# Retimed early schedule of a fused WKV and FFN kernel: unit, residual and weight-piece slots, start-up order on four engines, and another PSUM bank for the last channel transpose

A Trainium2 kernel in raw Bass, reviewed for correctness before it was run.

## The reference

~~~python
import numpy as np
import jax
import jax.numpy as jnp
def _softmax(x, axis=-1):
    return jax.nn.softmax(x, axis=axis)
def _gelu(x):
    return jax.nn.gelu(x, approximate=True)
def _silu(x):
    return jax.nn.silu(x)
def _sigmoid(x):
    return jax.nn.sigmoid(x)
def _layernorm(x, axis=-1, eps=1e-05):
    m = jnp.mean(x, axis=axis, keepdims=True)
    v = jnp.var(x, axis=axis, keepdims=True)
    return (x - m) / jnp.sqrt(v + eps)
def _scatter_add(tgt, idx, src, axis=0):
    return tgt.at[idx].add(src)
def _segment_sum(src, seg, n):
    return jax.ops.segment_sum(src, seg, n)
kernel_name = 'mk_flamingo_gated_d1_seqx_r2_4f3292'
def setup_inputs(seed: int=0):
    np.random.seed(seed)
    _w = jnp.asarray
    def _rec_inputs():
        import jax
        import jax.numpy as jnp
        _rk = jax.random.key(seed)
        x = 0.0001212 + 1 * jax.random.normal(jax.random.fold_in(_rk, 1), (4, 1024, 1024), jnp.float32)
        _lenS = 1024 - jax.random.randint(jax.random.fold_in(_rk, 7), (4,), 0, max(1, 1024 // 4) + 1, jnp.int32)
        _lenS2 = 1024 - jax.random.randint(jax.random.fold_in(_rk, 8), (4,), 0, max(1, 1024 // 4) + 1, jnp.int32)
        _ctx_2048P = jax.random.normal(jax.random.fold_in(_rk, 11), (4, 16, 1024), jnp.float32)
        _ctx_2048c = jax.random.dirichlet(jax.random.fold_in(_rk, 511), 0.3 * jnp.ones((16,), jnp.float32), (4, 1024))
        _ctx_2048t = jnp.einsum('bsk,bkd->bsd', _ctx_2048c, _ctx_2048P)
        _ctx_2048t = _ctx_2048t * jax.lax.rsqrt(jnp.mean(jnp.square(_ctx_2048t)) + 1e-12) * 0.953939
        ctx_2048 = 0.000173663 + 1.0001 * (_ctx_2048t + 0.3 * jax.random.normal(jax.random.fold_in(_rk, 611), (4, 1024, 1024), jnp.float32))
        _g = jax.random.normal(jax.random.fold_in(_rk, 9001), (2, 1), jnp.float32)
        _g = jnp.sign(_g) * jnp.maximum(jnp.abs(_g), 1.0) + (_g == 0) * 1.0
        g_xattn = _g[0]
        g_ffn = _g[1]
        return (x, ctx_2048, g_xattn, g_ffn)
    x, ctx_2048, g_xattn, g_ffn = _rec_inputs()
    def _L0_xattn_setup():
        import jax, jax.numpy as jnp
        import numpy as np
        B_DIM, T_DIM, C_DIM = (16, 512, 1024)
        def _wkv(w, u, k, v):
            Bn, Tn, Cn = k.shape
            NEG_INF = jnp.float32(-1e+38)
            def step(carry, kv_t):
                p, q, o = carry
                kt, vt = kv_t
                no = jnp.maximum(o, u + kt)
                A = jnp.exp(o - no)
                E = jnp.exp(u + kt - no)
                y = (A * p + E * vt) / (A * q + E)
                no2 = jnp.maximum(w + o, kt)
                A2 = jnp.exp(w + o - no2)
                E2 = jnp.exp(kt - no2)
                return ((A2 * p + E2 * vt, A2 * q + E2, no2), y)
            init = (jnp.zeros((Bn, Cn), k.dtype), jnp.zeros((Bn, Cn), k.dtype), jnp.full((Bn, Cn), NEG_INF, k.dtype))
            kT = jnp.moveaxis(k, 1, 0)
            vT = jnp.moveaxis(v, 1, 0)
            _, yT = jax.lax.scan(step, init, (kT, vT))
            return jnp.moveaxis(yT, 0, 1)
        key = jax.random.key(seed)
        k1, k2, k3, k4 = jax.random.split(key, 4)
        w = -jnp.exp(jax.random.normal(k1, (C_DIM,), jnp.float32))
        u = jax.random.normal(k2, (C_DIM,), jnp.float32)
        k = jax.random.normal(k3, (B_DIM, T_DIM, C_DIM), jnp.float32)
        v = jax.random.normal(k4, (B_DIM, T_DIM, C_DIM), jnp.float32)
        return {'B': B_DIM, 'T': T_DIM, 'C': C_DIM, 'w': w, 'u': u, 'k': k, 'v': v}
    _L0_xattn_all = _L0_xattn_setup()
    _L0_xattn_in = {k: v for k, v in _L0_xattn_all.items() if k in ('w', 'u')}
    del _L0_xattn_all
    def _L0_ffn_setup():
        import jax, jax.numpy as jnp
        import numpy as np
        key = jax.random.key(seed)
        k1, k2, k3, k4, k5 = jax.random.split(key, 5)
        B, L, H, N = (2, 1024, 1024, 4096)
        x = jax.random.normal(k1, (B, L, H), dtype=jnp.float32)
        W0 = jax.random.normal(k2, (N, H), dtype=jnp.float32) * (1.0 / np.sqrt(H))
        bias0 = jax.random.normal(k3, (N,), dtype=jnp.float32) * 0.02
        W1 = jax.random.normal(k4, (H, N), dtype=jnp.float32) * (1.0 / np.sqrt(N))
        bias1 = jax.random.normal(k5, (H,), dtype=jnp.float32) * 0.02
        return {'x': x, 'W0': W0, 'bias0': bias0, 'W1': W1, 'bias1': bias1}
    _L0_ffn_all = _L0_ffn_setup()
    _L0_ffn_in = {k: v for k, v in _L0_ffn_all.items() if k in ('W0', 'bias0', 'W1', 'bias1')}
    del _L0_ffn_all
    return {'x': x, 'ctx_2048': ctx_2048, 'g_xattn': g_xattn, 'g_ffn': g_ffn, 'L0_xattn_w': _L0_xattn_in['w'], 'L0_xattn_u': _L0_xattn_in['u'], 'L0_ffn_W0': _L0_ffn_in['W0'], 'L0_ffn_bias0': _L0_ffn_in['bias0'], 'L0_ffn_W1': _L0_ffn_in['W1'], 'L0_ffn_bias1': _L0_ffn_in['bias1']}
def reference(x, ctx_2048, g_xattn, g_ffn, L0_xattn_w, L0_xattn_u, L0_ffn_W0, L0_ffn_bias0, L0_ffn_W1, L0_ffn_bias1):
    import jax
    import jax.numpy as jnp
    def _L0_xattn_ref(B, T, C, w, u, k, v):
        import jax, jax.numpy as jnp
        import numpy as np
        B_DIM, T_DIM, C_DIM = (16, 512, 1024)
        def _wkv(w, u, k, v):
            Bn, Tn, Cn = k.shape
            NEG_INF = jnp.float32(-1e+38)
            def step(carry, kv_t):
                p, q, o = carry
                kt, vt = kv_t
                no = jnp.maximum(o, u + kt)
                A = jnp.exp(o - no)
                E = jnp.exp(u + kt - no)
                y = (A * p + E * vt) / (A * q + E)
                no2 = jnp.maximum(w + o, kt)
                A2 = jnp.exp(w + o - no2)
                E2 = jnp.exp(kt - no2)
                return ((A2 * p + E2 * vt, A2 * q + E2, no2), y)
            init = (jnp.zeros((Bn, Cn), k.dtype), jnp.zeros((Bn, Cn), k.dtype), jnp.full((Bn, Cn), NEG_INF, k.dtype))
            kT = jnp.moveaxis(k, 1, 0)
            vT = jnp.moveaxis(v, 1, 0)
            _, yT = jax.lax.scan(step, init, (kT, vT))
            return jnp.moveaxis(yT, 0, 1)
        return _wkv(w, u, k, v)
    def _L0_ffn_ref(x, W0, bias0, W1, bias1):
        import jax, jax.numpy as jnp
        import numpy as np
        B, L, H = x.shape
        X = x.reshape(-1, H).astype(jnp.float16)
        D = jnp.dot(X.astype(jnp.float32), W0.T) + bias0
        D = jax.nn.gelu(D, approximate=False).astype(jnp.float16)
        E = jnp.dot(D.astype(jnp.float32), W1.T) + bias1
        return E.astype(jnp.float16).reshape(B, L, H)
    x = x + jnp.tanh(g_xattn[0]) * _L0_xattn_ref(4, 1024, 1024, L0_xattn_w, L0_xattn_u, _layernorm(x, axis=-1), ctx_2048)
    x = x + jnp.tanh(g_ffn[0]) * _L0_ffn_ref(_layernorm(x, axis=-1), L0_ffn_W0, L0_ffn_bias0, L0_ffn_W1, L0_ffn_bias1)
    return x
_drawn_inputs = setup_inputs
def setup_inputs(seed=0):
    import zlib
    import numpy as np
    out = dict(_drawn_inputs(seed))
    spreads = {}
    factors = {'L0_ffn_bias0': 6.154, 'L0_ffn_bias1': 4.195}
    for name, (base, spread) in spreads.items():
        noise = np.random.default_rng([zlib.crc32(name.encode()), seed]).standard_normal(out[name].shape)
        drawn = base * np.exp(spread * noise) if base else spread * noise
        out[name] = jnp.asarray(drawn.astype(out[name].dtype))
    for name, factor in factors.items():
        out[name] = (out[name] * factor).astype(out[name].dtype)
    return out
~~~

## The kernel before

This version passed the check below.

Parts that the change does not touch are left out, as marked.

~~~python
from contextlib import ExitStack
import numpy as np
import concourse.bass as bass
from concourse import mybir
ALU = mybir.AluOpType
ACT = mybir.ActivationFunctionType
F32 = mybir.dt.float32
F16 = mybir.dt.float16
P = 128
B, L, H, N = 4, 1024, 1024, 4096
CB = H // P
TILES = L // P
HALF = 512
HT = HALF // P
UNITS = 2 * CB
NB = N // P
Q = 4
STEPS = NB // Q
GROUPS1 = 2 * NB
GROUPS = GROUPS1 + 2 * CB
SLOTS = 4 * NB
BANKS = 3
RING1, RING2 = 5, 3
EPS = 1e-5
W_SCALE = 1024.0
U_MAX = 88.0
SEED = 1e-30
QUARTER = HALF // 2
FIRST = 3 * CB
LAST = FIRST + (B - 1) * UNITS
def chunk(n):
    ch, c = divmod(n, CB)
    if ch < 2:
        return 0, 0, QUARTER * ch, QUARTER, c
    return (ch - 1) // 2, (ch - 1) % 2, 0, HALF, c
LAG = 25
EARLY = ([(0, nb) for nb in range(LAG)] + [(1, nb) for nb in range(12)] +
         [x for j in range(NB - LAG) for x in ((0, LAG + j), (1, 12 + 2 * j), (1, 13 + 2 * j))] +
         [(1, nb) for nb in range(12 + 2 * (NB - LAG), NB)])
AT = {x: i for i, x in enumerate(EARLY)}
EXTRA = len(EARLY) - NB
UNIT_SLOT = {}
ADD_SLOT = {}
LN1_SLOT = {}
MEAN_SLOT = {}
VAR_AFTER, DEV_AFTER, SCALE_AFTER = 6, 8, 11
KEY_SLOT = {}
SECOND, THIRD = LAG - 3, len(EARLY) - 3
def place_front():
    for i, (k, a) in enumerate(((1, 4), (1, 7), (1, 9), (1, 11), (7, 14), (7, 16), (12, 18), (12, 21))):
        UNIT_SLOT[CB + i], ADD_SLOT[CB + i] = k, a
    for i, (k, a) in enumerate(((31, 35), (32, 40), (36, 44), (40, 48), (45, 53), (49, 56), (52, 58), (56, 60))):
        UNIT_SLOT[2 * CB + i], ADD_SLOT[2 * CB + i] = k, a
    at = EXTRA
    for i, k in enumerate((43, 46, 49, 52, 56, 59, 62, 66, 69, 72, 76, 79, 82, 85, 89, 92)):
        UNIT_SLOT[FIRST + i] = at + k
    for i in range(HT):
        LN1_SLOT[2 * HT + i] = at + 33 + i
        LN1_SLOT[3 * HT + i] = at + 52 + 2 * i
    for h in range(2):
        MEAN_SLOT[2 + h] = at + 98 + 13 * h
    for i in range(HT):
        LN1_SLOT[2 * TILES + i] = at + 112 + 2 * i
    for b in (1, 2):
        at, n, T = EXTRA + SLOTS * b, FIRST + UNITS * b, TILES * (b + 1)
        for i, k in enumerate((1, 4, 8, 12, 16, 20, 24, 28, 37, 40, 44, 48, 52, 56, 60, 64)):
            UNIT_SLOT[n + i] = at + k
        for i in range(HT):
# ... lines 69 to 73 left out
    for n in range(FIRST, LAST):
        KEY_SLOT[n] = UNIT_SLOT[n] - 2 if (n - FIRST) % UNITS == 0 else UNIT_SLOT[n - 1]
        ADD_SLOT[n] = UNIT_SLOT[n] + 3
place_front()
def at_slots(slot_of):
    return {k: [n for n in slot_of if slot_of[n] == k] for k in set(slot_of.values())}
UNITS_AT, KEYS_AT, ADDS_AT = at_slots(UNIT_SLOT), at_slots(KEY_SLOT), at_slots(ADD_SLOT)
LN1_AT = {k: T for T, k in LN1_SLOT.items()}
MEAN_AT = {k: half for half, k in MEAN_SLOT.items()}
VAR_AT = {k + VAR_AFTER: half for half, k in MEAN_SLOT.items()}
DEV_AT = {k + DEV_AFTER: half for half, k in MEAN_SLOT.items()}
CENTRE_AT = {k + 1 + i: (half, i) for half, k in MEAN_SLOT.items() for i in range(CB // 2)}
SCALE_AT = {k + SCALE_AFTER + i: (half, i) for half, k in MEAN_SLOT.items() for i in range(CB // 2)}
WITH_UNIT = ((0,), (1,), (2,), (3, 4), (5,), (6,), (7,), (8,))
BEHIND = (9, 10, 11)
PREP_SLOT = {12 + j: s for j, s in enumerate((0, 1, 3, 5, 7, 9, 10, 12, 14, 16, 18, 19, 21))}
PREP_SLOT.update({LAG + j: s for j, s in enumerate((33, 35, 37, 40, 43, 46, 49))})
PREP_AT = {k: g for g, k in PREP_SLOT.items()}
STORE_ORDER = (0, 1, 2, 3, 6, 8, 9, 7, 10, 11, 12, 13, 14, 4, 5, 24, 16, 17, 18, 19, 20, 21, 22, 23, 15, 25, 26,
               27, 28, 29, 30, 31)
STORE_POS = {g: i for i, g in enumerate(STORE_ORDER)}
STORE_POS.update({g: g for g in range(NB, 2 * NB)})
STORE_AT = {3 + 19 * i // 10: g for i, g in enumerate(STORE_ORDER)}
def group_of(b, k):
    if k < GROUPS1:
        return EXTRA + GROUPS * b + k
    return EXTRA + GROUPS * b + GROUPS1 + (k - GROUPS1) // Q if k % Q == Q - 1 else None
def ring_slot(g):
    if g < NB:
        return g % RING1, g // RING1
    slot = (g - NB) % RING2
    return slot, (g - NB) // RING2 + len(range(slot, NB, RING1))
def build(nc, x, xT, vT, consts, wrow, w0, w1, out):
    x2_dram = nc.dram_tensor("x2_dram", (B, CB, P, 2, HALF), F32).ap()
    x2_view = x2_dram.rearrange("b (h c) p u t -> b c u p h t", h=2)
    norms_dram = nc.dram_tensor("norms_dram", (2 * B, HT, P, 2), F32).ap()
    var_dram = nc.dram_tensor("var_dram", (2 * B, 2, HALF), F32).ap()
    parts_dram = nc.dram_tensor("parts_dram", (2 * STEPS, P, 2 * Q * 1024), F16).ap()
    with ExitStack() as ctx:
        def sb(name, shape, dt=F32):
            return ctx.enter_context(nc.sbuf_tensor(name, shape, dt))
        def ps(name, shape, dt=F32):
            return ctx.enter_context(nc.psum_tensor(name, shape, dt))
        def sem(name):
            return ctx.enter_context(nc.semaphore(name))
        def sems(name, n=2):
            return [sem(f"{name}{i}") for i in range(n)]
        share = sb("share", [P, P])
        ident, ident16 = sb("ident", [P, P]), sb("ident16", [P, P], F16)
        small = sb("small", [P, 2 + 3 * CB + NB + B * CB])
        gates, w_, u_ = small[:, 0:2], small[:, 2:2 + CB], small[:, 2 + CB:2 + 2 * CB]
# ... lines 125 to 129 left out
        wp, uu, bonus, shift = sb("wp", [P, CB]), sb("uu", [P, CB]), sb("bonus", [P, CB]), sb("shift", [P, 2, CB])
        grow = sb("grow", [P, H])
        xin = sb("xin", [P, HT, H])
        norms = [xin[:, 2 + i, :].rearrange("p (t k) -> p t k", k=2) for i in range(2)]
# ... lines 134 to 141 left out
        V = sb("V", [P, 2, HALF])
        V4 = V[:, :, :].rearrange("p k (i t) -> p (k i) t", i=2)
        scans = sb("scans", [P, 4 * 2 * (QUARTER + 1)])
        S = scans[:, 0:4 * (HALF + 1)].rearrange("p (j k t) -> p j k t", j=2, k=2)
# ... lines 146 to 148 left out
        XT = sb("XT", [P, CB, L], F16)
        DT = sb("DT", [P, NB, L], F16)
        stage = sb("stage", [P, RING2, 1024])
        W = sb("W", [P, 2, 2, Q, 1024], F16)
# ... lines 153 to 157 left out
        acc = [accs[:, i, :] for i in range(BANKS)]
        front = [ps(f"front{i}", [P, 2, HALF]) for i in range(2)]
        back = ps("back", [P, CB, P], F16)
        s_const, s_wrow = sem("s_const"), sem("s_wrow")
        s_pool0, s_dve0, s_act0 = (sem(f"s_{n}") for n in ("pool0", "dve0", "act0"))
        x_landed, v4_landed, v_landed = sems("x_landed", HT), sems("v4_landed", 4), sems("v_landed")
        xT_landed = sems("xT_landed", 8)
# ... lines 165 to 183 left out
        def unit_banks(n):
            if n >= 2 * CB:
                pair = front[n % 2]
                return pair[:, 0, :], pair[:, 1, :]
            bank = front[n % 4 // 2 if n >= CB else 0][:, n % 2, :]
            return bank[:, 0:QUARTER], bank[:, QUARTER:]
        def scan_of(n):
            return S4[:, n % 4, :, :] if n < 2 * CB else S[:, n % 2, :, :]
        def token_banks(T):
            if T == 0:
                return accs[:, 0:2, :]
            return front[(1, 0, 1)[T - 1] if T < HT else T % 2][:, :, :]
        def normalised(engine, T):
            if T in (0, 4, 6):
                engine.wait_ge(xh0_ready, {0: 1, 4: 2, 6: 3}[T])
            else:
                engine.wait_ge(xh_ready, {1: 1, 2: 2, 3: 3, 5: 4, 7: 5}[T])
        def channel_bank(T):
            return acc[2].bitcast(F16).rearrange("p (c t) -> p c t", c=CB) if T == 1 else back[:, :, :]
        def piece(g, part):
            if g >= NB:
                return W[:, (g // Q) % 2, part, g % Q:g % Q + 1, :]
            i = g if g < LAG else 8 + g - LAG
            if i < 4:
                return X2h[:, CB + 2 * i + part:CB + 2 * i + part + 1, :]
            if i < 6:
                at = 4 * (i - 4) + 2 * part
                return XT[:, at:at + 2, HALF:]
            if 8 <= i < 16:
                return W[:, (i - 8) // Q, part, i % Q:i % Q + 1, :]
            if 16 <= i < 24:
                at = 4 * (i - 16) + 2 * part
                return DT[:, at:at + 2, HALF:]
            at = 8 * {6: 1, 7: 2, 24: 3}[i] + 4 * part
            return DT[:, at:at + 4, QUARTER:HALF]
        def piece_block(g, part, c):
            ap = piece(g, part)
            per = CB // ap.shape[1]
            return ap[:, c // per, P * (c % per):P * (c % per + 1)]
        def stored(engine, g):
            engine.wait_ge(w_stored[STORE_POS[g] % 8], 32 * (STORE_POS[g] // 8 + 1))
# ... lines 225 to 228 left out
        def _(sp):
            def load_x(T):
                half, slot = T // HT, T % HT if T < TILES else T % 2
                if HT <= T < TILES + 2:
# ... lines 233 to 283 left out
            def store_piece(g):
# ... lines 285 to 289 left out
                hi, lo = piece(g, 0), piece(g, 1)
                for part, ap in enumerate((hi, lo)):
                    sp.dma_start(to[:, part, :].rearrange("p (k n) -> p k n", k=ap.shape[1]), ap)\
                        .then_inc(w_stored[pos % 8], 16)
            def load_parts(s, groups):
                sp.wait_ge(mm_done, groups)
                parts_to_w(sp, s)
            def load_xo(b, s):
                if b or s >= 2:
                    sp.wait_ge(out_stored[s % 2], 16 * (HT * b + s // 2))
                sp.wait_ge(x2_stored[b % 2], 16 * CB * (b // 2 + 1))
                if b == 0 and s < 2:
                    sp.wait_ge(lo_done, NB)
                sp.dma_start(xo[:, s % 2, :].rearrange("p (h t) -> p h t", h=2), x2_view[b, s // 2, s % 2])\
                    .then_inc(xo_landed[s % 2], 16)
            def store_out(b, s):
                sp.wait_ge(out_added, 2 * CB * b + 2 * (s + 1))
                sp.dma_start(out[b, s], xo[:, s % 2, :]).then_inc(out_stored[s % 2], 16)
            load_x(0)
            sp.dma_start(grow[:, :], wrow).then_inc(s_wrow, 16)
            load_x(1)
            for n in range(2):
                load_v(n)
            for g in range(RING1):
                load_piece(g)
            for n in range(2, 4):
                load_v(n)
            for n in range(4):
                load_xT(n)
            for T in range(2, HT):
                load_x(T)
            for n in range(4, CB):
                load_xT(n)
            for n in range(CB):
                load_v(n + 4)
                for g in WITH_UNIT[n]:
                    load_piece(g + RING1)
                if n >= 2:
                    load_xT(n + 6)
            for g in BEHIND:
                load_piece(g + RING1)
            for b in range(B):
                for k in range(0 if b else -EXTRA, SLOTS):
                    K = EXTRA + SLOTS * b + k
# ... lines 334 to 337 left out
                    if b == 0:
# ... lines 339 to 343 left out
                        if k == NB + 2 * Q:
                            for g in range(NB, NB + RING2):
                                load_piece(g)
                        g = None
                        if GROUPS1 - Q < k <= GROUPS1:
                            g = NB + k - GROUPS1 + Q - 1
                        elif GROUPS1 < k <= SLOTS - 2 * Q and (k - GROUPS1 - 1) % (2 * Q) < Q:
                            g = NB + Q * ((k - GROUPS1 - 1) // (2 * Q) + 1) + (k - GROUPS1 - 1) % (2 * Q)
                        if g is not None:
                            if g + RING2 < 2 * NB:
                                load_piece(g + RING2)
# ... lines 355 to 377 left out
                    if K - 1 in LN1_AT and LN1_AT[K - 1] >= TILES:
                        T = LN1_AT[K - 1]
# ... lines 380 to 427 left out
        def _(pool):
# ... lines 429 to 450 left out
            def residual(n):
# ... lines 452 to 470 left out
                if h == 0:
                    if n >= CB:
                        pool.wait_ge(seeded, n + 1 if b == 0 else n - CB + 1)
                    nc.gpsimd.tensor_copy(state[:, c, :], scan_of(n)[:, :, w]).then_inc(saved, 1)
                follows = {2 * CB - 4: None, 2 * CB - 3: 2 * CB, 2 * CB - 2: None, 2 * CB - 1: 2 * CB + 1}.get(
                    n, n + 4 if n < 2 * CB else n + 2)
                if follows is not None and follows < LAST:
                    pool.wait_ge(x2_done, n + 1)
                    seed(follows)
            def lo_piece(g):
                pool.wait_ge(ws_done, g + 1)
                hi, lo = piece(g, 0), piece(g, 1)
# ... lines 483 to 488 left out
                nc.gpsimd.tensor_tensor(tokens[:, 1, :], tokens[:, 0, :], power[:, :].to_broadcast([P, HT]), ALU.pow)\
                    .then_inc(dev_done, 1)
            rstd_of(0, 0)
            pool.wait_ge(s_const, 16)
            nc.gpsimd.tensor_tensor(seeds[:, :, :, 0], seeds[:, :, :, 1], v0, ALU.mult).then_inc(s_pool0, 1)
            pool.wait_ge(s_pool0, 8)
            pool.wait_ge(s_act0, 1)
            nc.gpsimd.tensor_tensor(seeds[:, :, :, 0], seeds[:, :, :, 0],
                                    tg[:, 0:1].to_broadcast([P, B * CB]).rearrange("p (b c) -> p b c", b=B),
                                    ALU.mult).then_inc(s_pool0, 1)
            pool.wait_ge(s_pool0, 9)
            rstd_of(0, 1)
            for n in range(4):
                seed(n)
            for n in range(CB):
                if n < CB - 1:
                    for g in WITH_UNIT[n]:
                        lo_piece(g)
                residual(n)
            rstd_of(0, 2)
            rstd_of(1, 0)
            rstd_of(1, 1)
            rstd_of(0, 3)
            for g in WITH_UNIT[CB - 1] + BEHIND:
                lo_piece(g)
            for b in range(B):
                for k in range(0 if b else -EXTRA, SLOTS):
                    K = EXTRA + SLOTS * b + k
                    if K == SECOND:
                        rstd_of(0, 4)
                        rstd_of(1, 2)
                        rstd_of(1, 3)
                        for T in range(5, 8):
                            rstd_of(0, T)
                    if K == THIRD:
                        for T in range(4, 8):
                            rstd_of(1, T)
                    if K + 1 in LN1_AT:
                        rstd_of(0, LN1_AT[K + 1])
                    if K == LN1_SLOT[TILES]:
                        pool.wait_ge(xn_ready, TILES)
                        nc.gpsimd.iota(ramp, [[-1, HALF]], base=0, channel_multiplier=0,
                                       allow_small_or_imprecise_dtypes=True).then_inc(ramp_ready, 1)
                    for n in ADDS_AT.get(K, ()):
                        residual(n)
                    if K in DEV_AT:
                        deviation(DEV_AT[K])
                    if K in PREP_AT:
                        lo_piece(PREP_AT[K])
                    if b == 0 and GROUPS1 - Q <= k < GROUPS1:
                        lo_piece(NB + k - GROUPS1 + Q)
                    if b == 0 and GROUPS1 <= k < SLOTS - 2 * Q and k % (2 * Q) < Q:
                        lo_piece(NB + Q * ((k - GROUPS1) // (2 * Q) + 1) + k % Q)
        @block.scalar
        def _(act):
            act.dma_start(small[:, :], consts).then_inc(s_const, 16)
            act.wait_ge(s_const, 16)
            nc.scalar.activation(tg[:, :], gates, ACT.Tanh).then_inc(s_act0, 1)
            act.wait_ge(s_wrow, 16)
            nc.scalar.activation(grow[:, :], grow[:, :], ACT.Relu).then_inc(s_act0, 1)
            NORM_AT = {SECOND + 3: 4, SECOND + 5: 5, SECOND + 6: 6, SECOND + 8: 7}
            def norm_x(T):
                act.wait_ge(offset_done, T + 1)
                row = xin[:, T % HT, :]
                nc.scalar.activation(row, row, ACT.Identity, bias=offset[:, T:T + 1],
                                     scale=rstd[:, 0, T % 2, 1:2]).then_inc(xn_done, 1)
            def exps(n):
                b, h, _, _, c = chunk(n)
                if b == 0:
                    act.wait_ge(kt_done, n + 1)
                else:
                    act.wait_ge(k_ready, n - FIRST + 1)
                if n == 0:
                    act.wait_ge(s_dve0, 6)
                lack = 1 if b and h else 0
                bank = unit_banks(n)[0]
                nc.scalar.activation(bank, bank, ACT.Exp, bias=shift[:, lack, c:c + 1]).then_inc(e_ready, 1)
            def norm_x2(T):
                act.wait_ge(offset2_done, {0: 1, 4: 2, 6: 3}[T])
# ... lines 568 to 577 left out
            def square(half, c):
                act.wait_ge(centred, CB * (half - 2) + c + 1)
                if half > 2 or c >= 2:
                    act.wait_ge(added, CB * (half - 2) + c - 1)
                nc.scalar.activation(front[1][:, c % 2, :], X2[:, CB * (half % 2) + c, :], ACT.Square)\
                    .then_inc(squared, 1)
            def load_parts(s, groups):
                act.wait_ge(mm_done, groups)
                parts_to_w(act, s)
            def hi_piece(g):
                s = g // Q
                slot, n = ring_slot(g)
                act.wait_ge(wst_landed[slot], 16 * (n + 1))
                if LAG <= g < NB:
                    act.wait_ge(mm_done, AT[1, g - LAG + 8] + 1)
                    stored(act, g - LAG + 8)
                elif s >= STEPS:
                    v = s - STEPS
                    act.wait_ge(mm_done, EXTRA + (GROUPS1 - Q * (2 - v) + Q if v < 2 else GROUPS1 + 2 * (v - 1)))
# ... lines 597 to 603 left out
            def gelu_early(m):
# ... lines 605 to 608 left out
                nc.scalar.activation(DT[:, nb, QUARTER * quarter:QUARTER * (quarter + 1)],
                                     acc[m % BANKS][:, 0:QUARTER], ACT.Gelu,
                                     bias=b0[:, nb:nb + 1], scale=1.0 / W_SCALE).then_inc(acc_drained, 1)
            def gelu(b, k):
                m = EXTRA + GROUPS * b + k
                half, nb = divmod(k, NB) if b == 0 else (k % 2, k // 2)
                act.wait_ge(mm_done, m + 1)
                nc.scalar.activation(DT[:, nb, HALF * half:HALF * (half + 1)], acc[m % BANKS], ACT.Gelu,
                                     bias=b0[:, nb:nb + 1], scale=1.0 / W_SCALE).then_inc(acc_drained, 1)
            def round_e(b, g):
                m = EXTRA + GROUPS * b + GROUPS1 + g
                act.wait_ge(mm_done, m + 1)
                if b or g >= 2:
                    act.wait_ge(out_added, 2 * CB * b + g - 1)
                nc.scalar.activation(e16[:, g % 2, :], acc[m % BANKS], ACT.Identity,
                                     bias=b1[:, g // 2:g // 2 + 1], scale=1.0 / W_SCALE).then_inc(acc_drained, 1)
            norm_x(0)
            act.wait_ge(s_dve0, 2)
            nc.scalar.activation(decay[:, :], wn[:, :], ACT.Exp).then_inc(s_act0, 1)
            act.wait_ge(s_dve0, 4)
            nc.scalar.activation(bonus[:, :], uu[:, :], ACT.Exp).then_inc(s_act0, 1)
            norm_x(1)
            for n in range(CB):
                exps(n)
                for g in WITH_UNIT[n]:
                    hi_piece(g)
            hi_piece(BEHIND[0])
            norm_x(2)
            norm_x2(0)
            norm_x(3)
            copy_xt(0)
            copy_xt(1)
            for g in BEHIND[1:]:
                hi_piece(g)
            for b in range(B):
                for k in range(0 if b else -EXTRA, SLOTS):
                    K = EXTRA + SLOTS * b + k
                    if (b, k) in ((0, NB), (1, 0)):
                        for slot in range(8):
                            act.wait_ge(w_stored[slot], 32 * (NB // 8) * (b + 1))
                    if b == 0 and NB <= k < 2 * NB - Q and k % Q == 0:
                        load_parts((k - NB) // Q + 1, EXTRA + k)
                    if b and k % (2 * Q) == 0 and not (b == B - 1 and k == SLOTS - 2 * Q):
                        load_parts((k // (2 * Q) + 1) % (2 * STEPS),
                                   EXTRA + GROUPS * b if k == 0 else group_of(b, k - 1) + 1)
                    for n in UNITS_AT.get(K, ()):
                        exps(n)
                    if K in (SECOND + 2, SECOND + 3):
                        copy_xt(K - SECOND)
                    if K in NORM_AT:
                        norm_x(NORM_AT[K])
                    for T in {THIRD + 1: (4,), THIRD + 2: (5,), THIRD + 3: (6, 7)}.get(K, ()):
                        copy_xt(T)
                    if K in (THIRD, THIRD + 1):
# ... lines 663 to 667 left out
                    if K < len(EARLY):
                        gelu_early(K)
                    elif k < GROUPS1:
                        gelu(b, k)
                    elif k % Q == Q - 1:
                        round_e(b, (k - GROUPS1) // Q)
                    if K in PREP_AT:
                        hi_piece(PREP_AT[K])
                    if b == 0 and GROUPS1 - Q - 1 <= k < GROUPS1 - 1:
                        hi_piece(NB + k - GROUPS1 + Q + 1)
                    if b == 0 and GROUPS1 - 1 <= k < SLOTS - 2 * Q - 1 and (k + 1) % (2 * Q) < Q:
                        hi_piece(NB + Q * ((k + 1 - GROUPS1) // (2 * Q) + 1) + (k + 1) % Q)
        @block.vector
        def _(dve):
# ... lines 682 to 703 left out
            def stats_x(T):
                sums_x(T)
                moments(0, T)
            def offset_x(T):
                dve.wait_ge(rstd_done[0], T + 1)
                nc.vector.tensor_scalar(offset[:, T:T + 1], mv[:, 0, T % 2, 0:1], rstd[:, 0, T % 2, 1:2], -1.0,
                                        ALU.mult, ALU.mult).then_inc(offset_done, 1)
            def lessen_x(T):
                row = xin[:, T % HT, :]
                dve.wait_ge(xn_done, T + 1)
                if T == 0:
                    dve.wait_ge(s_act0, 2)
                nc.vector.scalar_tensor_tensor(row, grow[:, :], negt[:, T % TILES:T % TILES + 1], row,
                                               ALU.mult, ALU.add).then_inc(xn_ready, 1)
# ... lines 718 to 739 left out
            def keys(n):
                b, h, _, _, c = chunk(n)
                half, i = 2 * b + h, CB * h + c
                E = unit_banks(n)[0]
# ... lines 744 to 761 left out
            def unit(n):
                j, w, c = n % 2, chunk(n)[3], n % CB
                E, EV = unit_banks(n)
# ... lines 765 to 794 left out
            def centre(half, c):
                b = half // 2
                slot = X2[:, CB * (half % 2) + c, :]
                if c == 0:
                    dve.wait_ge(mean_done, half - 1)
                    dve.wait_ge(x2_stored[b % 2], 16 * CB * (b // 2 + 1))
                nc.vector.tensor_tensor(slot, slot, front[0][:, 0, :], ALU.subtract).then_inc(centred, 1)
            def add_square(half, c):
                dve.wait_ge(squared, CB * (half - 2) + c + 1)
                if c == 0:
                    if half > 2:
                        dve.wait_ge(var_done, half - 2)
                    nc.vector.tensor_copy(squares, front[1][:, 0, :]).then_inc(added, 1)
                else:
                    dve.wait_ge(added, CB * (half - 2) + c)
                    nc.vector.tensor_tensor(squares, squares, front[1][:, c % 2, :], ALU.add).then_inc(added, 1)
            def variance(half):
                dve.wait_ge(var_done, half - 1)
# ... lines 813 to 829 left out
            sums_x(1)
            offset_x(0)
            moments(0, 1)
            dve.wait_ge(s_const, 16)
            nc.vector.tensor_scalar(wp[:, :], w_, 0.0, None, ALU.max).then_inc(s_dve0, 1)
            nc.vector.tensor_scalar(wn[:, :], w_, 0.0, None, ALU.min).then_inc(s_dve0, 1)
            dve.wait_ge(s_dve0, 2)
            nc.vector.tensor_tensor(uu[:, :], u_, wp[:, :], ALU.add).then_inc(s_dve0, 1)
            offset_x(1)
            dve.wait_ge(s_dve0, 3)
            nc.vector.tensor_scalar(uu[:, :], uu[:, :], U_MAX, None, ALU.min).then_inc(s_dve0, 1)
            dve.wait_ge(s_pool0, 7)
            lessen_x(0)
            dve.wait_ge(s_dve0, 4)
            nc.vector.tensor_scalar(shift[:, 0, :], uu[:, :], 0.0, -0.5, ALU.max, ALU.mult).then_inc(s_dve0, 1)
            dve.wait_ge(s_dve0, 5)
            nc.vector.scalar_tensor_tensor(shift[:, 1, :], wp[:, :], float(-HALF), shift[:, 0, :],
                                           ALU.mult, ALU.add).then_inc(s_dve0, 1)
            lessen_x(1)
            dve.wait_ge(s_act0, 4)
            for n in range(CB):
                unit(n)
            stats_x(2)
            stats_x2(0)
            sums_x2(1)
            offset_x2(0)
            moments(1, 1)
            offset_x(2)
            norm_x2(1)
            stats_x(3)
            lessen_x(2)
            offset_x(3)
            lessen_x(3)
            for b in range(B):
                for k in range(0 if b else -EXTRA, SLOTS):
                    K = EXTRA + SLOTS * b + k
                    if K == SECOND:
                        stats_x(4)
                        stats_x2(2)
                        stats_x2(3)
                        norm_x2(2)
                        offset_x(4)
                        norm_x2(3)
                        for T in range(5, 8):
                            stats_x(T)
                            offset_x(T)
                            lessen_x(T - 1)
                        lessen_x(7)
                    if K == THIRD:
                        for T in (4, 6):
                            stats_x2(T)
                            sums_x2(T + 1)
                            offset_x2(T)
                            moments(1, T + 1)
                            norm_x2(T + 1)
                    if K + 1 in LN1_AT:
                        stats_x(LN1_AT[K + 1])
                    for n in KEYS_AT.get(K, ()):
                        keys(n)
                    for n in UNITS_AT.get(K, ()):
                        unit(n)
                    if K in CENTRE_AT:
# ... lines 892 to 908 left out
        def _(pe):
            def transpose_piece(n, T):
                c, j = n % CB, T % 2 if n < 2 * CB else T % HT
                bank = unit_banks(n)[0]
                return nc.tensor.transpose(bank[:, P * j:P * (j + 1)], xin[:, T % HT, P * c:P * (c + 1)], ident[:, :])
            def unit(n):
                ch, c = divmod(n, CB)
                tiles = ((0, 1), (2, 3), range(HT, TILES))[ch]
                if c == 0:
                    pe.wait_ge(xn_ready, tiles[-1] + 1)
                if ch == 1 and c in (2, 3):
                    normalised(pe, 1)
                elif ch == 1 and c >= 4:
                    pe.wait_ge(y_done, n - 3)
                elif ch == 2 and c < 2:
                    normalised(pe, 2 + c)
                else:
                    pe.wait_ge(y_done, n - 1)
                for T in tiles:
                    mm = transpose_piece(n, T)
                mm.then_inc(kt_done, 1)
            def token_piece(T, c):
                return nc.tensor.transpose(token_banks(T)[:, c // HT, P * (c % HT):P * (c % HT + 1)],
                                           X2[:, CB * (T // HT) + c, P * (T % HT):P * (T % HT + 1)], ident[:, :])
            def tokens_x2(T):
                ready = (2 if T < HT else 3) * CB
                pe.wait_ge(x2_done, ready)
                pe.wait_ge(y_done, ready)
                normalised(pe, T - 2)
                for c in range(CB):
                    mm = token_piece(T, c)
                mm.then_inc(x2t_done, 1)
            def channels_x2(T):
                normalised(pe, T)
                if T > 1:
                    pe.wait_ge(xt_copied, T)
                for c in range(CB):
                    mm = nc.tensor.transpose(channel_bank(T)[:, c, :], xhs[T % 2][:, P * c:P * (c + 1)], ident16[:, :])
                mm.then_inc(xt_done, 1)
            def means(half):
                pe.wait_ge(sum_done, (CB - 1) * (half - 1))
                pe.wait_ge(y_done, FIRST + UNITS * (half // 2))
                if half % 2:
                    pe.wait_ge(dev_ready, half - 2)
                nc.tensor.matmul(front[0][:, 0, :], share[:, :], total[:, half % 2, :], start=True, stop=True)\
                    .then_inc(mean_done, 1)
            def variances(half):
                pe.wait_ge(added, CB * (half - 1))
                nc.tensor.matmul(front[0][:, 1, :], share[:, :], squares, start=True, stop=True)\
                    .then_inc(var_done, 1)
            def group_early(m):
                quarter, nb = EARLY[m]
                pe.wait_ge(lo_done, nb + 1)
                if m >= BANKS:
                    pe.wait_ge(acc_drained, m - BANKS + 1)
                for c in range(CB):
                    for part in range(2):
                        mm = nc.tensor.matmul(acc[m % BANKS][:, 0:QUARTER], piece_block(nb, part, c),
                                              XT[:, c, QUARTER * quarter:QUARTER * (quarter + 1)],
                                              start=(c == 0 and part == 0), stop=(c == CB - 1 and part == 1))
                mm.then_inc(mm_done, 1)
            def group1(b, k):
                m = EXTRA + GROUPS * b + k
                if b == 0:
                    half, nb = divmod(k, NB)
                    if nb % Q == 0:
                        pe.wait_ge(w_landed[(nb // Q) % 2], 16 * (nb // Q // 2 + 1))
                else:
                    nb, half = divmod(k, 2)
                    if k % (2 * Q) == 0:
                        pe.wait_ge(w_landed[(nb // Q) % 2], 16 * (Q + CB * (b - 1) + nb // Q // 2 + 1))
                if m >= BANKS:
                    pe.wait_ge(acc_drained, m - BANKS + 1)
                for c in range(CB):
                    for part in range(2):
                        mm = nc.tensor.matmul(acc[m % BANKS], W[:, (nb // Q) % 2, part, nb % Q, P * c:P * (c + 1)],
                                              XT[:, c, HALF * half:HALF * (half + 1)],
                                              start=(c == 0 and part == 0), stop=(c == CB - 1 and part == 1))
                mm.then_inc(mm_done, 1)
            def quarter2(b, k):
# ... lines 989 to 991 left out
                if b == 0 and half == 0:
                    pe.wait_ge(lo_done, NB + Q * s + q + 1)
                if b and half == 0 and q == 0:
                    pe.wait_ge(w_landed[s % 2], 16 * (Q + CB * (b - 1) + Q + s // 2 + 1))
                if q == 0:
                    pe.wait_ge(acc_drained, m - BANKS + 1)
                if g == 0 and q == Q - 1:
                    pe.wait_ge(acc_drained, EXTRA + GROUPS * b + GROUPS1)
                for c in range(CB):
                    nb = CB * q + c
# ... lines 1002 to 1005 left out
                if q == Q - 1:
                    mm.then_inc(mm_done, 1)
            pe.wait_ge(s_pool0, 7)
            for T in range(2):
                pe.wait_ge(xn_ready, T + 1)
                for n in range(2):
                    mm = transpose_piece(n, T)
                    if T == 1:
                        mm.then_inc(kt_done, 1)
            for n in range(2, CB + 2):
                if n < CB:
                    unit(n)
                c = n - 2
                pe.wait_ge(x2_done, c + 1)
                for T in range(2):
                    mm = token_piece(T, c)
# ... lines 1022 to 1025 left out
            for b in range(B):
                for k in range(0 if b else -EXTRA, SLOTS):
                    K = EXTRA + SLOTS * b + k
# ... lines 1029 to 1049 left out
                    if k == 0 and b:
                        pe.wait_ge(scaled, UNITS * b)
                    if K in (0, LAG, len(EARLY)):
                        pe.wait_ge(xt_copied, {0: 2, LAG: HT, len(EARLY): TILES}[K])
                    if K < len(EARLY):
                        group_early(K)
# ... lines 1056 to 1059 left out
def kernel(x, ctx_2048, g_xattn, g_ffn, L0_xattn_w, L0_xattn_u, L0_ffn_W0, L0_ffn_bias0, L0_ffn_W1,
# ... lines 1061 to 1082 left out
    args = {n: nc.dram_tensor(f"{n}_in", a.shape, mybir.dt.from_np(a.dtype), kind="ExternalInput").ap()
            for n, a in arrays.items()}
    out = nc.dram_tensor("out", (B, CB, P, L), F32, kind="ExternalOutput").ap()
# ... lines 1086 to 1089 left out
~~~

## The change

The change smooths the front of the kernel, where batch 0's WKV chunks, the layer norms and the splitting of W0 into fp16 high and low pieces overlap the first matmul groups. Chunk 1 and 2 units, their residual adds and the preparation of pieces 12 to 24 move by a slot or so to spread the load. At start-up the second x tile loads before `grow`, the Relu on `grow` follows the first `norm_x`, and the weight pieces move ahead of later norms. Token tile 7's channel transpose gets a free front bank so that it need not wait for tile 6 to be copied out of `back`.

~~~diff
--- before.py
+++ after.py
@@ -46,11 +46,11 @@
 VAR_AFTER, DEV_AFTER, SCALE_AFTER = 6, 8, 11
 KEY_SLOT = {}
 SECOND, THIRD = LAG - 3, len(EARLY) - 3
 def place_front():
-    for i, (k, a) in enumerate(((1, 4), (1, 7), (1, 9), (1, 11), (7, 14), (7, 16), (12, 18), (12, 21))):
+    for i, (k, a) in enumerate(((2, 5), (2, 7), (2, 10), (2, 12), (8, 14), (8, 16), (13, 19), (13, 21))):
         UNIT_SLOT[CB + i], ADD_SLOT[CB + i] = k, a
-    for i, (k, a) in enumerate(((31, 35), (32, 40), (36, 44), (40, 48), (45, 53), (49, 56), (52, 58), (56, 60))):
+    for i, (k, a) in enumerate(((31, 36), (32, 40), (36, 44), (40, 48), (45, 53), (49, 57), (53, 60), (57, 61))):
         UNIT_SLOT[2 * CB + i], ADD_SLOT[2 * CB + i] = k, a
     at = EXTRA
     for i, k in enumerate((43, 46, 49, 52, 56, 59, 62, 66, 69, 72, 76, 79, 82, 85, 89, 92)):
         UNIT_SLOT[FIRST + i] = at + k
@@ -85,9 +85,9 @@
 CENTRE_AT = {k + 1 + i: (half, i) for half, k in MEAN_SLOT.items() for i in range(CB // 2)}
 SCALE_AT = {k + SCALE_AFTER + i: (half, i) for half, k in MEAN_SLOT.items() for i in range(CB // 2)}
 WITH_UNIT = ((0,), (1,), (2,), (3, 4), (5,), (6,), (7,), (8,))
 BEHIND = (9, 10, 11)
-PREP_SLOT = {12 + j: s for j, s in enumerate((0, 1, 3, 5, 7, 9, 10, 12, 14, 16, 18, 19, 21))}
+PREP_SLOT = {12 + j: s for j, s in enumerate((0, 2, 4, 6, 8, 10, 12, 14, 16, 17, 19, 21, 22))}
 PREP_SLOT.update({LAG + j: s for j, s in enumerate((33, 35, 37, 40, 43, 46, 49))})
 PREP_AT = {k: g for g, k in PREP_SLOT.items()}
 STORE_ORDER = (0, 1, 2, 3, 6, 8, 9, 7, 10, 11, 12, 13, 14, 4, 5, 24, 16, 17, 18, 19, 20, 21, 22, 23, 15, 25, 26,
                27, 28, 29, 30, 31)
@@ -198,9 +198,10 @@
                 engine.wait_ge(xh0_ready, {0: 1, 4: 2, 6: 3}[T])
             else:
                 engine.wait_ge(xh_ready, {1: 1, 2: 2, 3: 3, 5: 4, 7: 5}[T])
         def channel_bank(T):
-            return acc[2].bitcast(F16).rearrange("p (c t) -> p c t", c=CB) if T == 1 else back[:, :, :]
+            bank = {1: acc[2], 7: front[0][:, 0, :]}.get(T)
+            return back[:, :, :] if bank is None else bank.bitcast(F16).rearrange("p (c t) -> p c t", c=CB)
         def piece(g, part):
             if g >= NB:
                 return W[:, (g // Q) % 2, part, g % Q:g % Q + 1, :]
             i = g if g < LAG else 8 + g - LAG
@@ -305,10 +306,10 @@
             def store_out(b, s):
                 sp.wait_ge(out_added, 2 * CB * b + 2 * (s + 1))
                 sp.dma_start(out[b, s], xo[:, s % 2, :]).then_inc(out_stored[s % 2], 16)
             load_x(0)
+            load_x(1)
             sp.dma_start(grow[:, :], wrow).then_inc(s_wrow, 16)
-            load_x(1)
             for n in range(2):
                 load_v(n)
             for g in range(RING1):
                 load_piece(g)
@@ -500,17 +501,17 @@
             rstd_of(0, 1)
             for n in range(4):
                 seed(n)
             for n in range(CB):
-                if n < CB - 1:
-                    for g in WITH_UNIT[n]:
-                        lo_piece(g)
+                for g in WITH_UNIT[n]:
+                    lo_piece(g)
                 residual(n)
             rstd_of(0, 2)
             rstd_of(1, 0)
             rstd_of(1, 1)
+            lo_piece(BEHIND[0])
             rstd_of(0, 3)
-            for g in WITH_UNIT[CB - 1] + BEHIND:
+            for g in BEHIND[1:]:
                 lo_piece(g)
             for b in range(B):
                 for k in range(0 if b else -EXTRA, SLOTS):
                     K = EXTRA + SLOTS * b + k
@@ -543,10 +544,8 @@
         def _(act):
             act.dma_start(small[:, :], consts).then_inc(s_const, 16)
             act.wait_ge(s_const, 16)
             nc.scalar.activation(tg[:, :], gates, ACT.Tanh).then_inc(s_act0, 1)
-            act.wait_ge(s_wrow, 16)
-            nc.scalar.activation(grow[:, :], grow[:, :], ACT.Relu).then_inc(s_act0, 1)
             NORM_AT = {SECOND + 3: 4, SECOND + 5: 5, SECOND + 6: 6, SECOND + 8: 7}
             def norm_x(T):
                 act.wait_ge(offset_done, T + 1)
                 row = xin[:, T % HT, :]
@@ -622,8 +621,10 @@
                     act.wait_ge(out_added, 2 * CB * b + g - 1)
                 nc.scalar.activation(e16[:, g % 2, :], acc[m % BANKS], ACT.Identity,
                                      bias=b1[:, g // 2:g // 2 + 1], scale=1.0 / W_SCALE).then_inc(acc_drained, 1)
             norm_x(0)
+            act.wait_ge(s_wrow, 16)
+            nc.scalar.activation(grow[:, :], grow[:, :], ACT.Relu).then_inc(s_act0, 1)
             act.wait_ge(s_dve0, 2)
             nc.scalar.activation(decay[:, :], wn[:, :], ACT.Exp).then_inc(s_act0, 1)
             act.wait_ge(s_dve0, 4)
             nc.scalar.activation(bonus[:, :], uu[:, :], ACT.Exp).then_inc(s_act0, 1)
@@ -631,16 +632,15 @@
             for n in range(CB):
                 exps(n)
                 for g in WITH_UNIT[n]:
                     hi_piece(g)
-            hi_piece(BEHIND[0])
-            norm_x(2)
+            for g in BEHIND:
+                hi_piece(g)
             norm_x2(0)
-            norm_x(3)
             copy_xt(0)
             copy_xt(1)
-            for g in BEHIND[1:]:
-                hi_piece(g)
+            norm_x(2)
+            norm_x(3)
             for b in range(B):
                 for k in range(0 if b else -EXTRA, SLOTS):
                     K = EXTRA + SLOTS * b + k
                     if (b, k) in ((0, NB), (1, 0)):
@@ -856,10 +856,10 @@
             moments(1, 1)
             offset_x(2)
             norm_x2(1)
             stats_x(3)
+            offset_x(3)
             lessen_x(2)
-            offset_x(3)
             lessen_x(3)
             for b in range(B):
                 for k in range(0 if b else -EXTRA, SLOTS):
                     K = EXTRA + SLOTS * b + k
@@ -871,10 +871,10 @@
                         offset_x(4)
                         norm_x2(3)
                         for T in range(5, 8):
                             stats_x(T)
+                            lessen_x(T - 1)
                             offset_x(T)
-                            lessen_x(T - 1)
                         lessen_x(7)
                     if K == THIRD:
                         for T in (4, 6):
                             stats_x2(T)
@@ -939,9 +939,11 @@
                     mm = token_piece(T, c)
                 mm.then_inc(x2t_done, 1)
             def channels_x2(T):
                 normalised(pe, T)
-                if T > 1:
+                if T == 7:
+                    normalised(pe, 6)
+                elif T > 1:
                     pe.wait_ge(xt_copied, T)
                 for c in range(CB):
                     mm = nc.tensor.transpose(channel_bank(T)[:, c, :], xhs[T % 2][:, P * c:P * (c + 1)], ident16[:, :])
                 mm.then_inc(xt_done, 1)
~~~

## The check

The check is the build for the chip, then a run in the instruction-level simulator with its race detector on. The run must end, and the outputs must be finite and agree with the reference within bounds. The ways it can end:

A. it passes
B. a data race: two accesses to the same memory (SBUF, PSUM or DRAM) that nothing orders, a PSUM bank conflict among them
C. a semaphore race: a wait that different increments can meet, or an increment or clear that is not ordered with a wait and can change what the wait sees
D. deadlock or hang: instructions wait on each other for ever, whether the build finds the cycle, the simulator stops, or the run times out
E. NaN or inf turns up in an output or on the way
F. wrong values: finite, but they differ from the reference by more than the check allows
G. a read of memory that was never written or still holds another tile's data, or an access out of bounds
H. the build refuses the kernel: no space, an operand or instruction that the hardware rules do not allow, or a check of the builder such as low-precision accumulation
I. the chip stops the program with an error

## The review, before the run

**Constants.** `EARLY` has 25 + 12 + 21 + 6 = 64 entries. So EXTRA = 32, SECOND = 22 and THIRD = 61. `EARLY[0..24]` is `(0, nb)` with nb = 0..24.

**Piece preparation against SECOND (least trusted).** `PREP_SLOT` maps g = 12 + j to the new tuple. Its last entry, j = 12, puts g = 24 at slot 22; before it was 21. Slot 22 is SECOND. In the pool loop the `if K == SECOND:` block comes first and `if K in PREP_AT: lo_piece(PREP_AT[K])` comes later. So `lo_piece(24)` now runs after `rstd_of(0, 4)`, `rstd_of(1, 2)`, `rstd_of(1, 3)` and `rstd_of(0, 5..7)`. The dependencies, traced:

- Pool: `rstd_of(0, 6)` needs the moments that DVE's `stats_x(6)` makes. The body of `rstd_of` is not shown, but it has no other source for them.
- DVE: at SECOND the order is `stats_x(5)`, `lessen_x(4)`, `offset_x(5)`, `stats_x(6)`. `lessen_x(4)` has `dve.wait_ge(xn_done, T + 1)`, which is 5.
- ACT: `norm_x` calls 0 to 3 give `xn_done` = 4. The fifth increment is `norm_x(4)`, at `NORM_AT[SECOND + 3]`, K = 25. ACT reaches it only after `gelu_early(24)` at K = 24, which consumes group 24 and so needs `mm_done` 25.
- PE: `group_early(24)` has `pe.wait_ge(lo_done, nb + 1)`, which is 25. Pieces 0 to 23 give 24; the 25th increment is `lo_piece(24)`.
- Pool: `lo_piece(24)` stands behind `rstd_of(0, 6)`.

The cycle is closed: pool waits on DVE, DVE on ACT, ACT on PE, PE on pool. With slot 21 the old code issued `lo_piece(24)` before the block. Groups 25 to 36 use pieces 0 to 11, so pool could then sit in the block without starving PE. Swapping `lessen_x(T - 1)` with `offset_x(T)` does not break the cycle, because `stats_x(6)` follows `lessen_x(4)` in both orders.

**Other pieces.** g = 12..23 sit at slots 0, 2, 4, 6, 8, 10, 12, 14, 16, 17, 19, 21. Each is no later than the group that needs it, and before SECOND.

**Start-up order.** `s_act0` is still Tanh, Relu, decay, bonus, so the waits for 1, 2 and 4 mean the same things. `norm_x(0)` does not need `grow`; `lessen_x(0)` waits for `s_act0` 2. `lo_piece(8)` before `residual(7)` needs `hi_piece(8)`, which follows `exps(7)` and not that residual. `lo_piece(9)` before `rstd_of(0, 3)` needs `hi_piece(9)`, which ACT now issues before `norm_x2(0)`. `offset_x(3)` before `lessen_x(2)` needs only `rstd_of(0, 3)`. The waits that protect the parity slots of `mv` and `rstd` are not changed.

**Chunk 1 slots.** Units 12, 13, 14 and 15 at 8, 8, 13, 13 need seeds made by residuals 8, 9, 10 and 11 at 5, 7, 10, 12. Each seed comes earlier. Residual 15 at slot 21 precedes the token transposes that need `x2_done` 16.

**Tile 7's bank.** `front[0][:, 0, :]` last held tokens of tile 6, and `normalised(pe, 6)` waits for `xh0_ready` 3, after ACT has read them. The bitcast has the same [P, 8, 128] fp16 shape as tile 1's. The next writer is DVE `keys(24)` at K = 73, while `copy_xt(7)` is at ACT K = 64. Whether `keys` waits for that copy is in lines not shown, so a PSUM race there is the second suspicion. It lies well past K = 24.

**Numerics, shapes, memory.** No arithmetic, dtype or operand partition changes. No new unwritten read is visible.

A: 0.04, B: 0.04, C: 0.01, D: 0.89, E: 0.003, F: 0.007, G: 0.005, H: 0.004, I: 0.001

Forecast: D.

## The result

The version deadlocked.

~~~text
DeadlockException: Deadlock detected!
simulate(): machine quiescent with 24 timeline(s) still parked — deadlock:
  core 0 I-1488: parked on SemWait { wait: SyncWait { sync_type: semaphore, id: 148, ant_name: Some("ve_done0"), wait_mode: sem_ge_imm, wait_value: Some(7), wait_reg: None }, receive_overhead_ns: 35 }
  core 0 I-1490: parked on DeviceAcquire { device: Engine { engine: Pool, component: WAIT_STAGE }, role: OTHER, parts: DeviceParts { mask: 65535, mode: 0 } }
  core 0 I-1492: parked on DeviceAcquire { device: Engine { engine: Pool, component: WAIT_STAGE }, role: OTHER, parts: DeviceParts { mask: 65535, mode: 0 } }
  core 0 I-1494: parked on DeviceAcquire { device: Engine { engine: Pool, component: WAIT_STAGE }, role: OTHER, parts: DeviceParts { mask: 65535, mode: 0 } }
  core 0 I-1496: parked on DeviceAcquire { device: Engine { engine: Pool, component: WAIT_STAGE }, role: OTHER, parts: DeviceParts { mask: 65535, mode: 0 } }
  core 0 I-1498: parked on DeviceAcquire { device: Engine { engine: Pool, component: WAIT_STAGE }, role: OTHER, parts: DeviceParts { mask: 65535, mode: 0 } }
  core 0 I-15599: parked on DeviceAcquire { device: Engine { engine: Activation, component: ISSUE_QUEUE }, role: OTHER, parts: DeviceParts { mask: 65535, mode: 0 } }
  core 0 I-221: parked on SemWait { wait: SyncWait { sync_type: semaphore, id: 197, ant_name: Some("lo_done"), wait_mode: sem_ge_imm, wait_value: Some(25), wait_reg: None }, receive_overhead_ns: 0 }
  core 0 I-2357: parked on SemWait { wait: SyncWait { sync_type: semaphore, id: 198, ant_name: Some("mm_done"), wait_mode: sem_ge_imm, wait_value: Some(25), wait_reg: None }, receive_overhead_ns: 8 }
  core 0 I-2359: parked on DeviceAcquire { device: Engine { engine: Activation, component: WAIT_STAGE }, role: OTHER, parts: DeviceParts { mask: 65535, mode: 0 } }
  core 0 I-2361: parked on DeviceAcquire { device: Engine { engine: Activation, component: WAIT_STAGE }, role: OTHER, parts: DeviceParts { mask: 65535, mode: 0 } }
  core 0 I-2363: parked on DeviceAcquire { device: Engine { engine: Activation, component: WAIT_STAGE }, role: OTHER, parts: DeviceParts { mask: 65535, mode: 0 } }
  core 0 I-2365: parked on DeviceAcquire { device: Engine { engine: Activation, component: WAIT_STAGE }, role: OTHER, parts: DeviceParts { mask: 65535, mode: 0 } }
  core 0 I-2367: parked on DeviceAcquire { device: Engine { engine: Activation, component: WAIT_STAGE }, role: OTHER, parts: DeviceParts { mask: 65535, mode: 0 } }
[cut]
~~~

## The repair

A later version passed the same check. Against the failing version:

~~~diff
--- before.py
+++ after.py
@@ -43,19 +43,19 @@
 ADD_SLOT = {}
 LN1_SLOT = {}
 MEAN_SLOT = {}
 VAR_AFTER, DEV_AFTER, SCALE_AFTER = 6, 8, 11
 KEY_SLOT = {}
 SECOND, THIRD = LAG - 3, len(EARLY) - 3
 def place_front():
     for i, (k, a) in enumerate(((2, 5), (2, 7), (2, 10), (2, 12), (8, 14), (8, 16), (13, 19), (13, 21))):
         UNIT_SLOT[CB + i], ADD_SLOT[CB + i] = k, a
-    for i, (k, a) in enumerate(((31, 36), (32, 40), (36, 44), (40, 48), (45, 53), (49, 57), (53, 60), (57, 61))):
+    for i, (k, a) in enumerate(((31, 36), (32, 40), (36, 44), (40, 48), (45, 53), (49, 57), (53, 59), (57, 60))):
         UNIT_SLOT[2 * CB + i], ADD_SLOT[2 * CB + i] = k, a
     at = EXTRA
     for i, k in enumerate((43, 46, 49, 52, 56, 59, 62, 66, 69, 72, 76, 79, 82, 85, 89, 92)):
         UNIT_SLOT[FIRST + i] = at + k
     for i in range(HT):
         LN1_SLOT[2 * HT + i] = at + 33 + i
         LN1_SLOT[3 * HT + i] = at + 52 + 2 * i
     for h in range(2):
         MEAN_SLOT[2 + h] = at + 98 + 13 * h
@@ -513,18 +513,19 @@
             for g in BEHIND[1:]:
                 lo_piece(g)
             for b in range(B):
                 for k in range(0 if b else -EXTRA, SLOTS):
                     K = EXTRA + SLOTS * b + k
                     if K == SECOND:
                         rstd_of(0, 4)
                         rstd_of(1, 2)
                         rstd_of(1, 3)
+                    if K == LAG:
                         for T in range(5, 8):
                             rstd_of(0, T)
                     if K == THIRD:
                         for T in range(4, 8):
                             rstd_of(1, T)
                     if K + 1 in LN1_AT:
                         rstd_of(0, LN1_AT[K + 1])
                     if K == LN1_SLOT[TILES]:
                         pool.wait_ge(xn_ready, TILES)
@@ -738,19 +739,19 @@
                                         mv[:, 1, T % 2, 0:1], rstd[:, 1, T % 2, 1:2],
                                         ALU.subtract, ALU.mult).then_inc(xh_ready, 1)
             def keys(n):
                 b, h, _, _, c = chunk(n)
                 half, i = 2 * b + h, CB * h + c
                 E = unit_banks(n)[0]
                 m, r = norms[half % 2][:, :, 0], norms[half % 2][:, :, 1]
                 if i == 0:
                     if b == 1:
-                        normalised(dve, TILES - 2)
+                        dve.wait_ge(xt_copied, TILES)
                         normalised(dve, TILES - 1)
                     else:
                         dve.wait_ge(dev_ready, 2 * (b - 1))
                     dve.wait_ge(ramp_ready, 1)
                 else:
                     dve.wait_ge(y_done, n - 1)
                 dve.wait_ge(xT_landed[n % 8], 16 * (n // 8 + 1))
                 dve.wait_ge(norms_landed[half % 2], 16 * (half // 2))
                 at = n - FIRST + 1
~~~

## Which parts matter

Each of these was run through the same check:

- only the part of the repair at lines 52 to 52 (from `for i, (k, a) in enumerate(((31, 36), (32, 40), (36, 44), (40, 48), (4`) of the failing version: deadlocked, as before
- only the part of the repair at lines 522 to 522 (from `for T in range(5, 8):`) of the failing version: deadlocked, as before
- only the part of the repair at lines 747 to 747 (from `normalised(dve, TILES - 2)`) of the failing version: deadlocked, as before
- the repair without its part at lines 52 to 52 (from `for i, (k, a) in enumerate(((31, 36), (32, 40), (36, 44), (40, 48), (4`) of the failing version: deadlocked, as before
- the repair without its part at lines 522 to 522 (from `for T in range(5, 8):`) of the failing version: deadlocked, as before
- the repair without its part at lines 747 to 747 (from `normalised(dve, TILES - 2)`) of the failing version: failed with a data race ("PsumBankConflict: PSUM bank conflict (core 0): DVE WRITE(front0) and the earlier PE WRITE(front0) both use PSUM bank 3, partitions 0-31, and nothing orders them: the earlier instruction is PE instruction #1216 and engine DVE is only synchronized with PE instructions through #1184. Two engines may not access one 2048-byte PSUM bank within the same 32-partition quadrant at the same time, reads included and whether or not their bytes overlap (here partitions 0-127 on PE and 0-127 on DVE): the bank is one single-ported RAM per partition and the hardware does")

## Why

**First cycle, the one in the message.** `LAG` is 25, so `SECOND` is 22. The new `PREP_SLOT` tuple puts its last entry, piece 24, at slot 22 where it used to be 21. In each trip of the pool loop, `if K == SECOND:` stands above `if K in PREP_AT: lo_piece(PREP_AT[K])`. In code order the four participants stand as follows:

- Pool, K = 22: `rstd_of(0, 4)`, `rstd_of(1, 2)`, `rstd_of(1, 3)`, then `rstd_of(0, T)` for T = 5 to 7, and only then `lo_piece(24)`.
- DVE, K = 22: in the loop over T, `stats_x(5)`, `lessen_x(4)`, `offset_x(5)`, then `stats_x(6)`. `lessen_x(4)` waits for `xn_done` 5.
- ACT: `norm_x(0)` to `norm_x(3)` give `xn_done` 4. `norm_x(4)` is at `SECOND + 3`, K = 25, after `gelu_early(24)`.
- PE: `group_early(24)` has nb = 24, so `pe.wait_ge(lo_done, nb + 1)` asks for 25. Pieces 0 to 23 give only 24.

Pool waits for `stats_x(6)` on DVE, DVE for `norm_x(4)` on ACT, ACT for group 24 on PE, and PE for `lo_piece(24)` on pool, which stands behind the first wait. The message agrees. It shows one park on `lo_done` 25, one on `mm_done` 25 with later ACT instructions queued, and one on `ve_done0` 7 with later Pool instructions queued. The `ve_done0` wait is in lines left out, but 7 fits T = 6. The DVE wait is not in the printed part.

**Second cycle, not reached in this run.** `THIRD` is 64 − 3 = 61. The new chunk 2 table gives its last residual, n = 2·8 + 7 = 23, the add slot 61 in place of 60. On pool, `if K == THIRD:` with `rstd_of(1, T)` for T = 4 to 7 stands above `residual(n)`. On DVE, the block at `THIRD` begins with `stats_x2(4)`, which needs the token transposes of tile 4. In `tokens_x2`, `ready` for T = 4 is 3·8 = 24, and `pe.wait_ge(x2_done, ready)` needs the 24th residual. That is `residual(23)`, behind pool's `rstd_of(1, 4)`. The bodies of `stats_x2`, `rstd_of` and most of `residual` are left out, so the inner waits are inferred.

**Third fault, a race.** `channel_bank(7)` now uses `front[0][:, 0, :]`. `keys(24)` on DVE uses the same bank, since `unit_banks(24)` returns `front[0]`, and its waits on batch 0's tiles were `normalised(dve, TILES - 2)` and `normalised(dve, TILES - 1)`. Those cover the normalised rows. They do not cover PE's channel transposes of tile 7 or the copy that follows them.

**What the repair does.** All three parts are needed; the runs decide this.

- `if K == LAG:` moves `rstd_of(0, 5..7)` to K = 25, after `lo_piece(24)` at 22. Without it the kernel deadlocks.
- Add slots `(53, 59), (57, 60)` put `residual(23)` ahead of `THIRD`. Without them the kernel deadlocks even with the other two parts, which shows a deadlock separate from the first cycle.
- `dve.wait_ge(xt_copied, TILES)` orders `keys(24)` after the last copy. Without it the run ends in a `PsumBankConflict` on `front0` between DVE and PE.

Each of the three changes the order of execution, and each alone left the kernel deadlocked. The swaps of `lessen_x` and `offset_x`, the Relu on `grow`, the order of x loads and the start-up pieces all remain in the version that passes. So do slot 22 for piece 24 and tile 7's new bank, so remaining there does not by itself clear a part. The first cycle closes with `lessen_x(T - 1)` and `offset_x(T)` in either order, and the Relu on `grow`, the order of x loads and the start-up pieces are not steps of either cycle.

**Not settled.** The messages of the partial runs that deadlocked are not shown. Whether residual 22 also had to move from 60 to 59 was not run alone. Returning piece 24 to slot 21 in place of the `LAG` move is not run.

## On a chip

Both cycles would hang a chip, because the waits can never be met by in-order engine streams; the Trainium skill's "Debugging Trainium Hangs" lists an unsatisfiable set of semaphore waits as a cause of hangs. The latent race would be a real hazard too: the Trainium skill's "PSUM — Partial Sum Buffer" says that two engines in one bank and quadrant at the same time raise `PSUM_COLLISION`, and that colliding reads return wrong data and colliding writes are mostly dropped. No chip run is shown.

## The review in hindsight

The forecast was right, and the deciding step was comparing the last `PREP_SLOT` entry with `SECOND` and then with the order of the two `if` blocks in pool's trip. The review closed the ring through all four engines, and its values 25 and 25 are the ones in the message. It also saw that the `lessen_x` and `offset_x` swap does not matter.

It has a real gap. It wrote "THIRD = 61" and then, of the two unit tables, checked only "Chunk 1 slots". The chunk 2 tuple, changed in the same hunk, ends in `(57, 61)`. The same test of slot against block, together with `ready` = 24 in `tokens_x2`, would have pointed to the second cycle before any run.

The bank of tile 7 was named as the second suspicion, with K = 73 for `keys` against K = 64 for the copy. The run without that part of the repair confirmed it as a race. The waits of `keys` were in lines left out, so leaving it open was the right call.

## What to carry to other kernels

When a slot table of a hand-scheduled kernel changes, compare every new slot with every trip number that carries a block of waits, and read which comes first inside that trip. A move by one slot onto such a trip can put a producer behind a wait that depends on it. After one cycle is found, apply the same test to every other table in the change, because the first deadlock can hide later ones. When a PSUM bank gets a new user, find the bank's previous and next accesses on other engines, reads included, and the waits that order them against the new user's first and last access.
